# A change to a kernel

A Trainium2 kernel in Tile for eight cores. Each change is traced through the code before it is run; then its result is given, and at the end why.

## The inputs

From the reference program:

~~~python
kernel_name = 'mk_adj_resnorm_d1_adj_r2_ec4b5b'
_drawn_inputs = setup_float32
def setup_float32(seed: int=0):
    np.random.seed(seed)
    _w = jnp.asarray
    def _rec_inputs():
        import jax
        import jax.numpy as jnp
        _gk = jax.random.key(0)
        x = -0.0005207 + 1.001 * jax.random.normal(jax.random.fold_in(_gk, 1), (4096, 128), jnp.float32)
        _a = jax.random.bernoulli(jax.random.fold_in(_gk, 2), 0.00195312, (4096, 4096))
        _a = jnp.logical_or(_a, jnp.swapaxes(_a, -1, -2))
        _a = jnp.logical_or(_a, jnp.eye(4096, dtype=bool))
        _af = _a.astype(jnp.float32)
        _af = _af * jax.random.uniform(jax.random.fold_in(_gk, 3), (4096, 4096), jnp.float32, 0.05, 1)
        adj = _af
        return (x, adj)
    x, adj = _rec_inputs()
    def _L0_gnn_setup():
        import jax, jax.numpy as jnp
        import numpy as np
        N = 4096
        D = 128
        L = 3
        def _cxin_conv(x, a, eps, W, b):
            ax = a @ x
            h = ax + (1.0 + eps[0]) * ax
            for i in range(L):
                h = jax.nn.relu(h @ W[i].T + b[i])
            return h
        key = jax.random.key(0)
        ks = jax.random.split(key, 8)
        s = 1.0 / np.sqrt(D)
        return {'x1': jax.random.normal(ks[0], (N, D), jnp.float32), 'x2': jax.random.normal(ks[1], (N, D), jnp.float32), 'G1': jax.random.uniform(ks[2], (N, N), jnp.float32), 'G2': jax.random.uniform(ks[3], (N, N), jnp.float32), 'eps1': jnp.zeros((1,), jnp.float32), 'eps2': jnp.zeros((1,), jnp.float32), 'W1': jax.random.normal(ks[4], (L, D, D), jnp.float32) * s, 'b1': jnp.zeros((L, D), jnp.float32), 'W2': jax.random.normal(ks[5], (L, D, D), jnp.float32) * s, 'b2': jnp.zeros((L, D), jnp.float32), 'Wm': jax.random.normal(ks[6], (D, 2 * D), jnp.float32) * (1.0 / np.sqrt(2 * D)), 'bm': jnp.zeros((D,), jnp.float32)}
    _L0_gnn_all = _L0_gnn_setup()
    _L0_gnn_in = {k: v for k, v in _L0_gnn_all.items() if k in ('x2', 'eps1', 'eps2', 'W1', 'b1', 'W2', 'b2', 'Wm', 'bm')}
    del _L0_gnn_all
    return {'x': x, 'adj': adj, 'L0_gnn_x2': _L0_gnn_in['x2'], 'L0_gnn_eps1': _L0_gnn_in['eps1'], 'L0_gnn_eps2': _L0_gnn_in['eps2'], 'L0_gnn_W1': _L0_gnn_in['W1'], 'L0_gnn_b1': _L0_gnn_in['b1'], 'L0_gnn_W2': _L0_gnn_in['W2'], 'L0_gnn_b2': _L0_gnn_in['b2'], 'L0_gnn_Wm': _L0_gnn_in['Wm'], 'L0_gnn_bm': _L0_gnn_in['bm']}
def setup_float32(seed=0):
    import zlib
    import numpy as np
    out = dict(_drawn_inputs(seed))
    spreads = {'L0_gnn_b1': (0.0, 0.1), 'L0_gnn_b2': (0.0, 0.1), 'L0_gnn_bm': (0.0, 0.1)}
    factors = {}
    for name, (base, spread) in spreads.items():
        noise = np.random.default_rng([zlib.crc32(name.encode()), seed]).standard_normal(out[name].shape)
        drawn = base * np.exp(spread * noise) if base else spread * noise
        out[name] = jnp.asarray(drawn.astype(out[name].dtype))
    for name, factor in factors.items():
        out[name] = (out[name] * factor).astype(out[name].dtype)
    return out
def setup_inputs():
    return {k: jnp.asarray(v).astype(jnp.bfloat16) for k, v in setup_float32(0).items()}
~~~

## The kernel

This version passes the check below.

~~~python
import concourse.bass as bass
import concourse.tile as tile
from concourse import mybir
from concourse.libnrt import (
    PhysicalAddress,
    get_dma_mask_from_physical,
    logical_to_physical_core_id,
)
from concourse.masks import make_identity
BF = mybir.dt.bfloat16
F32 = mybir.dt.float32
ACT = mybir.ActivationFunctionType
ALU = mybir.AluOpType
EPS = 1e-5
ROWS = 512
KW = 2048
CHUNKS = [(0, 1024), (1024, 1024)]
BLOCKS = [("P", 0, 256), ("P", 256, 256), ("O", 0, 256), ("O", 256, 128), ("O", 384, 128)]
OWN = BLOCKS[2:]
MAIN = [
    ("P", 0, 0, 128), ("P", 0, 128, 128), ("P", 0, 256, 256),
    ("O", 0, 0, 256), ("O", 0, 256, 256),
    ("P", 1, 0, 256), ("P", 1, 256, 256),
    ("O", 1, 0, 256), ("O", 1, 256, 128), ("O", 1, 384, 128),
]
LOADS = [
    ("A", "P", 0, 0, 128), ("A", "P", 0, 128, 128), ("A", "P", 0, 256, 256),
    ("A", "O", 0, 0, 256), ("A", "O", 0, 256, 256),
    ("X", 1, 0), ("A", "P", 1, 0, 512), "W",
    ("A", "O", 1, 0, 256), ("A", "O", 1, 256, 256), "R",
]
SPLIT = [False, True, True]
EVERY = [3, 3, 3]
LOOK = 8
PREP_AT = 31
WARM = 9
ET = mybir.EngineType
def input_shard_spec():
    return {"adj": (("core_a", "core_b"), "hbm"), "L0_gnn_x2": ("hbm", None)}
def kernel(tc, ins, outs):
    nc = tc.nc
    x, adj = ins["x"], ins["adj"]
    x2 = ins["L0_gnn_x2"]
    eps1, eps2 = ins["L0_gnn_eps1"], ins["L0_gnn_eps2"]
    W1, b1 = ins["L0_gnn_W1"], ins["L0_gnn_b1"]
    W2, b2 = ins["L0_gnn_W2"], ins["L0_gnn_b2"]
    Wm, bm = ins["L0_gnn_Wm"], ins["L0_gnn_bm"]
    out = outs[0]
    def target(arm, rank):
        dst = PhysicalAddress.from_phys(
            logical_to_physical_core_id(arm.logical - arm.logical % 8 + rank, arm.node_id_4)
        )
        return dst, get_dma_mask_from_physical(arm.pa.phys, dst.phys)
    with (
        tc.sbuf_pool(name="const", bufs=1) as const,
        tc.sbuf_pool(name="big", bufs=1) as big,
        tc.psum_pool(name="acc", bufs=1) as accp,
        tc.psum_pool(name="ps", bufs=3) as psp,
    ):
        zero = const.tile([128, 512], BF, name="zero")
        nc.vector.memset(zero[:], 0.0)
        epsc = const.tile([128, 1], F32, name="epsc")
        nc.vector.memset(epsc[:], EPS)
        ones = const.tile([1, 128], BF, name="ones")
        nc.vector.memset(ones[:], 1.0)
        ident = const.tile([128, 128], BF, name="ident")
        make_identity(nc, ident[:])
        X = [
            [big.tile([128, cw // 128, 128], BF, name=f"X{ci}_{br}") for br in range(2)]
            for ci, (_, cw) in enumerate(CHUNKS)
        ]
        A = {}
        wn = const.tile([128, 8, 128], BF, name="wn")
        def load_x(ci, br, eng, off):
            c0, cw = CHUNKS[ci]
            src = (x, x2)[br][bass.ds(off + c0, cw), :] if br == 0 else x2[c0 : c0 + cw, :]
            eng.dma_start(out=X[ci][br][:], in_=src.rearrange("(p k) d -> p k d", p=128))
        def load_a(who, ci, r0, nr, off):
            c0, cw = CHUNKS[ci]
            seg = cw // 4
            t = big.tile([128, nr // 32, seg], BF, name=f"A{who}{ci}_{r0}")
            A.setdefault((who, ci), []).append((r0, nr, t))
            for a in range(4):
                nc.sync.dma_start(
                    out=t[32 * a : 32 * a + 32],
                    in_=adj[bass.ds(off + r0, nr), c0 + a * seg : c0 + (a + 1) * seg].rearrange(
                        "(i p) f -> p i f", p=32
                    ),
                )
        def load_w():
            nc.sync.dma_start(
                out=wn[:, 0:3], in_=W1.rearrange("l o i -> (l o) i").rearrange("(p k) i -> p k i", k=3)
            )
            nc.sync.dma_start(
                out=wn[:, 3:6], in_=W2.rearrange("l o i -> (l o) i").rearrange("(p k) i -> p k i", k=3)
            )
            nc.sync.dma_start(out=wn[:, 6:8], in_=Wm.rearrange("o (h i) -> o h i", h=2))
        with tc.manual_schedule(engines={ET.PE, ET.DVE, ET.Activation, ET.SP}):
            load_x(0, 1, nc.scalar, 0)
            load_x(1, 1, nc.scalar, 0)
            ppid = nc.gpsimd.partition_id()
            load_x(0, 0, nc.gpsimd, (ppid % 2) * KW)
            pid = nc.sync.partition_id()
            half = pid % 2
            where = {"O": half * ROWS, "P": ROWS - half * ROWS}
            xr = [const.tile([128, nr // 128, 128], BF, name=f"xr{i}") for i, (_, _, nr) in enumerate(OWN)]
            for item in LOADS:
                if item == "W":
                    load_w()
                elif item == "R":
                    for i, (_, r0, nr) in enumerate(OWN):
                        nc.sync.dma_start(
                            out=xr[i][:],
                            in_=x[bass.ds(pid * ROWS + r0, nr), :].rearrange("(p k) d -> p k d", p=128),
                        )
                elif item[0] == "X":
                    load_x(*item[1:], nc.sync, half * KW)
                else:
                    load_a(*item[1:], where[item[1]])
            wps = psp.tile([128, 512], F32, name="wps", tag="m")
            for _ in range(WARM):
                nc.tensor.matmul(wps[:], zero[:, 0:128], zero[:], start=True, stop=True)
            warm = const.tile([128, 1], F32, name="warm")
            nc.scalar.activation(warm[:], epsc[:], ACT.Sqrt)
            bn = const.tile([8, 128], BF, name="bn")
            nc.gpsimd.dma_start(out=bn[0:3], in_=b1[:, :])
            nc.gpsimd.dma_start(out=bn[3:6], in_=b2[:, :])
            bm4 = const.tile([1, 4, 128], BF, name="bm4")
            nc.gpsimd.dma_start(out=bm4[:], in_=bm[:].unsqueeze(0).unsqueeze(0).to_broadcast([1, 4, 128]))
            ep = const.tile([128, 2], BF, name="ep")
            nc.gpsimd.dma_start(out=ep[:, 0:1], in_=eps1[:].unsqueeze(0).to_broadcast([128, 1]))
            nc.gpsimd.dma_start(out=ep[:, 1:2], in_=eps2[:].unsqueeze(0).to_broadcast([128, 1]))
            recv = [const.tile([128, 7, nr // 128, 128], BF, name=f"recv{i}") for i, (_, _, nr) in enumerate(OWN)]
            for r in recv:
                nc.gpsimd.memset(r[:], 0.0)
            part = [const.tile([128, 2, 256], BF, name=f"part{i}") for i in range(2)]
            mine = [const.tile([128, 2, 256], BF, name=f"mine{i}") for i in range(2)]
            wT = const.tile([128, 8, 128], BF, name="wT")
            bT = const.tile([128, 6], F32, name="bT")
            e2 = const.tile([128, 2], F32, name="e2")
            def prep():
                for h in range(2):
                    pw = psp.tile([128, 3, 128], BF, name="pw", tag="m")
                    for k in range(3):
                        nc.tensor.transpose(pw[:, k], wn[:, 3 * h + k], ident[:])
                    nc.scalar.copy(
                        wT[:, 3 * h : 3 * h + 3].rearrange("i l o -> i (l o)").rearrange("i (p k) -> i k p", k=3),
                        pw[:],
                    )
                pm = psp.tile([128, 3, 128], BF, name="pm", tag="m")
                for k in range(2):
                    nc.tensor.transpose(pm[:, k], wn[:, 6 + k], ident[:])
                nc.tensor.transpose(pm[:, 2, 0:6], bn[0:6], ident[0:6, 0:6])
                nc.scalar.copy(wT[:, 6:8], pm[:, 0:2])
                nc.scalar.copy(bT[:], pm[:, 2, 0:6])
                nc.scalar.activation(e2[:], ep[:], ACT.Copy, bias=2.0)
            tags = ["fin0", "fin1", "acc0", "acc1", "acc2"]
            acc = [
                accp.tile([128, 512], F32, name=f"acc{i}", tag=tags[i])[:, 0 : 2 * nr].rearrange(
                    "p (b i q) -> p b i q", b=2, q=32
                )
                for i, (_, _, nr) in enumerate(BLOCKS)
            ]
            started = [False] * len(BLOCKS)
            T = {}
            def transp(who, ci, r0, nr, b):
                nb, ni = CHUNKS[ci][1] // 256, nr // 32
                (src,) = [
                    t[:, (r0 - a0) // 32 : (r0 - a0) // 32 + ni] for a0, n, t in A[who, ci] if a0 <= r0 and r0 + nr <= a0 + n
                ]
                A32 = src.rearrange("p i f -> p (i f)").bitcast(F32)
                A32 = A32.rearrange("p (i j b) -> p i b j", i=ni, b=nb)
                t = big.tile([128, ni, 32, 2], BF, name=f"T{who}{ci}_{r0}_{b}")
                t32 = t[:].rearrange("p i q t -> p (i q t)").bitcast(F32).rearrange("p (i q) -> p i q", i=ni)
                nc.vector.transpose(t32, A32[:, :, b, :])
                T[who, ci, r0, b] = t
            def mm(who, ci, r0, nr, b, brs):
                t = T[who, ci, r0, b]
                for tt in range(2):
                    for br in brs:
                        for i, (w, s0, snr) in enumerate(BLOCKS):
                            lo, hi = max(r0, s0), min(r0 + nr, s0 + snr)
                            if w != who or lo >= hi:
                                continue
                            i0, n = (lo - r0) // 32, (hi - lo) // 32
                            o0 = (lo - s0) // 32
                            nc.tensor.matmul(
                                acc[i][:, br, o0 : o0 + n],
                                X[ci][br][:, b * 2 + tt, :],
                                t[:, i0 : i0 + n, :, tt],
                                start=not started[i],
                                stop=who == "P" and ci == 1 and b == 3 and tt == 1 and br == 1 and hi == s0 + snr,
                            )
                            started[i] = True
            def add(i):
                _, s0, snr = OWN[i]
                for br in range(2):
                    nc.tensor.matmul(
                        acc[2 + i][:, br],
                        ident[:],
                        mine[s0 // 256][:, br, s0 % 256 : s0 % 256 + snr],
                        start=False,
                        stop=br == 1,
                    )
            Y = {}
            def mlp(i, split):
                _, r0, nr = OWN[i]
                nk = nr // 128
                fin = accp.tile([128, 512], F32, name=f"fin{i}", tag="acc0" if i == 2 else f"fin{i}")
                fin = fin[:, 0:nr].rearrange("p (k d) -> p k d", d=128)
                nc.tensor.matmul(fin, ident[:], xr[i][:], start=True, stop=False)
                nc.tensor.matmul(fin, ones[:], bm4[:, 0:nk], start=False, stop=False)
                h = []
                for br in range(2):
                    t = const.tile([128, nr], BF, name=f"h{i}_{br}_0")
                    src = acc[2 + i][:, br].rearrange("p i q -> p (i q)")
                    if br == 0 or not split:
                        nc.scalar.activation(t[:], src, ACT.Copy, scale=e2[:, br : br + 1])
                    else:
                        nc.vector.tensor_scalar(t[:], src, e2[:, br : br + 1], None, ALU.mult)
                    h.append(t)
                yield
                for l in range(3):
                    for br in range(2):
                        p = psp.tile([128, nr], F32, name=f"mm{i}_{br}", tag="m")
                        nc.tensor.matmul(p[:], wT[:, 3 * br + l], h[br][:], start=True, stop=True)
                        t = const.tile([128, nr], BF, name=f"h{i}_{br}_{l + 1}")
                        bias = bT[:, 3 * br + l : 3 * br + l + 1]
                        if br == 0 or not split:
                            nc.scalar.activation(t[:], p[:], ACT.Relu, bias=bias)
                        else:
                            nc.vector.tensor_scalar(t[:], p[:], bias, 0.0, ALU.add, ALU.max)
                        h[br] = t
                    yield
                for br in range(2):
                    hv = h[br][:].rearrange("p (r k) -> p k r", k=nk)
                    for k in range(nk):
                        nc.tensor.matmul(
                            fin[:, k], hv[:, k], wT[:, 6 + br], start=False, stop=(br == 1 and k == nk - 1)
                        )
                st = const.tile([128, nk, 6], F32, name=f"st{i}")
                mv = const.tile([128, nk, 2], F32, name=f"mv{i}")
                for k in range(nk):
                    nc.vector.bn_stats(st[:, k], fin[:, k])
                for k in range(nk):
                    nc.vector.bn_aggr(mv[:, k], st[:, k])
                sd = const.tile([128, nk], F32, name=f"sd{i}")
                nc.scalar.activation(sd[:], mv[:, :, 1], ACT.Sqrt, bias=epsc[:])
                yield
                rs = const.tile([128, nk], F32, name=f"rs{i}")
                nc.vector.reciprocal(rs[:], sd[:])
                y = const.tile([128, nk, 128], BF, name=f"y{i}")
                for k in range(nk):
                    nc.vector.tensor_scalar(
                        y[:, k], fin[:, k], mv[:, k, 0:1], rs[:, k : k + 1], ALU.subtract, ALU.mult
                    )
                Y[i] = y
                yield
            steps = []
            for n, (who, ci, r0, nr) in enumerate(MAIN):
                bs = range(CHUNKS[ci][1] // 256)
                if n:
                    steps += [(who, ci, r0, nr, b, (0, 1)) for b in bs]
                else:
                    steps += [(who, ci, r0, nr, b, (br,)) for br in (1, 0) for b in bs]
            done = set()
            def ahead(s):
                for q in steps[s : s + LOOK + 1]:
                    if q[:5] not in done:
                        done.add(q[:5])
                        transp(*q[:5])
            def exchange():
                with tc.collective(
                    replica_groups=[list(range(8))], shared_outs=[m[:] for m in mine], sems=2,
                    alternate_barrier_sems=True,
                ) as cc:
                    for arm in tc.SwitchCoreId([mybir.EngineType.Pool], n=512):
                        dst, mask = target(arm, (arm.logical % 8) ^ 1)
                        for i in range(2):
                            cc.remote_dma(
                                mine[i][:],
                                part[i][:],
                                remote_sem=cc.sems[i],
                                pid=dst.pnc,
                                routing_id=dst.rid,
                                dma_engine_mask=mask,
                            )
                        for i in range(2):
                            cc.wait_inc(cc.sems[i], 16, acquire=[mine[i][:]])
            live = []
            for s, st_ in enumerate(steps):
                ahead(s)
                mm(*st_)
                if s == PREP_AT:
                    prep()
                for g in list(live):
                    g[1] += 1
                    if g[1] % g[2] == 0 and next(g[0], "end") == "end":
                        live.remove(g)
                who, ci, r0, nr, b, brs = st_
                for i, (w, s0, snr) in enumerate(BLOCKS):
                    if (w, s0 + snr) != (who, r0 + nr) or ci != 1 or b != 3:
                        continue
                    if w == "P":
                        nc.scalar.copy(part[i][:], acc[i].rearrange("p b i q -> p b (i q)"))
                        if i == 1:
                            exchange()
                    else:
                        add(i - 2)
                        g = [mlp(i - 2, SPLIT[i - 2]), 0, EVERY[i - 2]]
                        next(g[0])
                        live.append(g)
            while live:
                for g in list(live):
                    if next(g[0], "end") == "end":
                        live.remove(g)
        with tc.collective(
            replica_groups=[list(range(8))], shared_outs=[r[:] for r in recv], sems=len(OWN),
            alternate_barrier_sems=True,
        ) as cc:
            cc.wait_entry_barrier(synchronizes=[r[:] for r in recv])
            for arm in tc.SwitchCoreId([mybir.EngineType.Pool], n=512):
                rank = arm.logical % 8
                dst, mask = target(arm, 0)
                for i in range(len(OWN)):
                    if rank:
                        cc.remote_dma(
                            recv[i][:, rank - 1],
                            Y[i][:],
                            remote_sem=cc.sems[i],
                            pid=dst.pnc,
                            routing_id=dst.rid,
                            dma_engine_mask=mask,
                        )
                    else:
                        cc.wait_inc(cc.sems[i], 3 * 16 + 4 * 8, acquire=[recv[i][:]])
        ov = out.rearrange("(r n) d -> r n d", r=8)
        def store(eng, i, own):
            _, r0, nr = OWN[i]
            if own:
                eng.dma_start(out=out[r0 : r0 + nr].rearrange("(p k) d -> p (k d)", p=128), in_=Y[i][:].rearrange("p k d -> p (k d)"))
            else:
                eng.dma_start(
                    out=ov[1:8, r0 : r0 + nr].rearrange("r (p k) d -> p r (k d)", p=128),
                    in_=recv[i][:].rearrange("p r k d -> p r (k d)"),
                )
        with tc.manual_schedule(engines={ET.Activation, ET.SP}):
            store(nc.sync, 0, True)
            store(nc.sync, 1, True)
            store(nc.sync, 0, False)
            store(nc.scalar, 2, True)
            store(nc.sync, 1, False)
            store(nc.scalar, 2, False)
~~~

## The check

Each version is built for the chip and then run in the instruction-level simulator with its race detector on. The run must end, and the outputs must be finite and agree with the reference within bounds. A version can fail by a data race, a semaphore race, a deadlock, NaN or inf, wrong values, a read of memory that it has not written, or a refusal by the build. The simulator fills memory that was never written with NaN and refuses most reads of bytes that still belong to an earlier tile. Tile gives a tile its slot at its first write; tiles of one tag take their slots in the order in which the code first writes them, while other ready work may be reordered; a deadlock over slots is found when the kernel is built.

## Change 1, to the kernel above

~~~diff
--- before.py
+++ after.py
@@ -18,22 +18,25 @@
 BLOCKS = [("P", 0, 256), ("P", 256, 256), ("O", 0, 256), ("O", 256, 128), ("O", 384, 128)]
 OWN = BLOCKS[2:]
 MAIN = [
-    ("P", 0, 0, 128), ("P", 0, 128, 128), ("P", 0, 256, 256),
-    ("O", 0, 0, 256), ("O", 0, 256, 256),
+    ("P", 0, 0, 256), ("P", 0, 256, 256),
+    ("O", 0, 0, 256),
     ("P", 1, 0, 256), ("P", 1, 256, 256),
-    ("O", 1, 0, 256), ("O", 1, 256, 128), ("O", 1, 384, 128),
+    ("O", 1, 0, 256),
+    ("O", 0, 256, 128), ("O", 1, 256, 128),
+    ("O", 0, 384, 128), ("O", 1, 384, 128),
 ]
 LOADS = [
-    ("A", "P", 0, 0, 128), ("A", "P", 0, 128, 128), ("A", "P", 0, 256, 256),
-    ("A", "O", 0, 0, 256), ("A", "O", 0, 256, 256),
-    ("X", 1, 0), ("A", "P", 1, 0, 512), "W",
-    ("A", "O", 1, 0, 256), ("A", "O", 1, 256, 256), "R",
+    ("A", 2, "P", 0, 0, 256), ("X", 0, 0), ("A", 2, "P", 0, 256, 256),
+    ("A", 2, "O", 0, 0, 256),
+    ("X", 1, 0), ("A", 2, "P", 1, 0, 256), ("A", 2, "P", 1, 256, 256),
+    ("A", 1, "O", 1, 0, 256), "W",
+    ("A", 1, "O", 0, 256, 256), ("A", 1, "O", 1, 256, 256), "R",
 ]
-SPLIT = [False, True, True]
+ENGS = ["AA", "VV", "AV"]
 EVERY = [3, 3, 3]
 LOOK = 8
 PREP_AT = 31
-WARM = 9
+WARM = 11
 ET = mybir.EngineType
 def input_shard_spec():
     return {"adj": (("core_a", "core_b"), "hbm"), "L0_gnn_x2": ("hbm", None)}
@@ -75,15 +78,16 @@
             c0, cw = CHUNKS[ci]
             src = (x, x2)[br][bass.ds(off + c0, cw), :] if br == 0 else x2[c0 : c0 + cw, :]
             eng.dma_start(out=X[ci][br][:], in_=src.rearrange("(p k) d -> p k d", p=128))
-        def load_a(who, ci, r0, nr, off):
+        def load_a(who, ci, r0, nr, queues):
             c0, cw = CHUNKS[ci]
             seg = cw // 4
             t = big.tile([128, nr // 32, seg], BF, name=f"A{who}{ci}_{r0}")
             A.setdefault((who, ci), []).append((r0, nr, t))
             for a in range(4):
-                nc.sync.dma_start(
+                eng, off = queues[a % len(queues)]
+                eng.dma_start(
                     out=t[32 * a : 32 * a + 32],
-                    in_=adj[bass.ds(off + r0, nr), c0 + a * seg : c0 + (a + 1) * seg].rearrange(
+                    in_=adj[bass.ds(off[who] + r0, nr), c0 + a * seg : c0 + (a + 1) * seg].rearrange(
                         "(i p) f -> p i f", p=32
                     ),
                 )
@@ -98,11 +102,13 @@
         with tc.manual_schedule(engines={ET.PE, ET.DVE, ET.Activation, ET.SP}):
             load_x(0, 1, nc.scalar, 0)
             load_x(1, 1, nc.scalar, 0)
-            ppid = nc.gpsimd.partition_id()
-            load_x(0, 0, nc.gpsimd, (ppid % 2) * KW)
             pid = nc.sync.partition_id()
             half = pid % 2
-            where = {"O": half * ROWS, "P": ROWS - half * ROWS}
+            ahalf = nc.scalar.partition_id() % 2
+            where = [
+                (nc.sync, {"O": half * ROWS, "P": ROWS - half * ROWS}),
+                (nc.scalar, {"O": ahalf * ROWS, "P": ROWS - ahalf * ROWS}),
+            ]
             xr = [const.tile([128, nr // 128, 128], BF, name=f"xr{i}") for i, (_, _, nr) in enumerate(OWN)]
             for item in LOADS:
                 if item == "W":
@@ -116,7 +122,7 @@
                 elif item[0] == "X":
                     load_x(*item[1:], nc.sync, half * KW)
                 else:
-                    load_a(*item[1:], where[item[1]])
+                    load_a(*item[2:], where[: item[1]])
             wps = psp.tile([128, 512], F32, name="wps", tag="m")
             for _ in range(WARM):
                 nc.tensor.matmul(wps[:], zero[:, 0:128], zero[:], start=True, stop=True)
@@ -203,7 +209,7 @@
                         stop=br == 1,
                     )
             Y = {}
-            def mlp(i, split):
+            def mlp(i, engs):
                 _, r0, nr = OWN[i]
                 nk = nr // 128
                 fin = accp.tile([128, 512], F32, name=f"fin{i}", tag="acc0" if i == 2 else f"fin{i}")
@@ -214,7 +220,7 @@
                 for br in range(2):
                     t = const.tile([128, nr], BF, name=f"h{i}_{br}_0")
                     src = acc[2 + i][:, br].rearrange("p i q -> p (i q)")
-                    if br == 0 or not split:
+                    if engs[br] == "A":
                         nc.scalar.activation(t[:], src, ACT.Copy, scale=e2[:, br : br + 1])
                     else:
                         nc.vector.tensor_scalar(t[:], src, e2[:, br : br + 1], None, ALU.mult)
@@ -226,7 +232,7 @@
                         nc.tensor.matmul(p[:], wT[:, 3 * br + l], h[br][:], start=True, stop=True)
                         t = const.tile([128, nr], BF, name=f"h{i}_{br}_{l + 1}")
                         bias = bT[:, 3 * br + l : 3 * br + l + 1]
-                        if br == 0 or not split:
+                        if engs[br] == "A":
                             nc.scalar.activation(t[:], p[:], ACT.Relu, bias=bias)
                         else:
                             nc.vector.tensor_scalar(t[:], p[:], bias, 0.0, ALU.add, ALU.max)
@@ -307,7 +313,7 @@
                             exchange()
                     else:
                         add(i - 2)
-                        g = [mlp(i - 2, SPLIT[i - 2]), 0, EVERY[i - 2]]
+                        g = [mlp(i - 2, ENGS[i - 2]), 0, EVERY[i - 2]]
                         next(g[0])
                         live.append(g)
             while live:
~~~

### Trace

1. The hunks in order.
- `MAIN`: ten entries regrouped. The first is now `("P", 0, 0, 256)`, and O rows 0-255 finish before O rows 256-511 start. This touches the step list and the order of writes to the five `acc` banks.
- `LOADS`: A items gain a queue count, `("X", 0, 0)` moves onto SP, `("A","P",1,...)` becomes two tiles, and `"W"` moves.
- `SPLIT` becomes `ENGS`, and `WARM` goes from 9 to 11. `PREP_AT = 31`, `EVERY` and `LOOK = 8` are unchanged context.
- `load_a`: a `queues` list replaces `off`, and pieces alternate over SP and Activation.
- The Pool `partition_id` and its load of `X[0][0]` go; `ahalf` on Activation and a two-entry `where` come in.
- The call site becomes `load_a(*item[2:], where[: item[1]])`.
- `mlp(i, engs)`: the engine is chosen per branch, in two places and at the caller.

2. `MAIN` as a step list. Entry 0 gives two branches times four b, which is 8 steps (0-7). Each other entry gives four:
- P0/256: 8-11; O0/0: 12-15; P1/0: 16-19; P1/256: 20-23; O1/0: 24-27.
- O0/256: 28-31; O1/256: 32-35; O0/384: 36-39; O1/384: 40-43.

The total is 44, as before, since the old list also has ten entries.

3. Are the accumulation flags right under the new order? Block P0's first matmul is step 0, br 1, tt 0, with `start=not started[0]` true. It clears the written bits of the bank. Branch 0 first arrives at step 4 without start, finds its columns clear and overwrites, as the Trainium skill's PSUM page describes for disjoint columns. Block P1 starts at 8, O0 at 12, O1 at 28 and O2 at 36, each in its own bank. For P, stop falls at ci 1, b 3, at steps 19 and 23, which are the last P steps of those blocks. For O, stop comes from `add`. Closed.

4. Does each block end after both of its chunks? The test `ci != 1 or b != 3` fires at s=19 (P0), 23 (P1), 27 (O0), 35 (O1) and 43 (O2). Chunk 0 for those rows lies at 0-7, 8-11, 12-15, 28-31 and 36-39, always earlier. `exchange()` is called at s=23, before the first `add(0)` at s=27, so `mine` has its writer first in the code. Nothing is lost here.

5. What does the body at s=27 need? After `add(0)` the loop creates `mlp(0, "AA")` and runs `next(g[0])` at once. That first section issues the two `fin` matmuls from `xr[0]`, `ones` and `bm4`, whose writers are all traced earlier. Then, with `engs[0] == "A"`, it issues
`nc.scalar.activation(t[:], src, ACT.Copy, scale=e2[:, br : br + 1])`.
Who writes `e2`? The only writer is the last line of `prep()`: `nc.scalar.activation(e2[:], ep[:], ACT.Copy, bias=2.0)`. The loop calls it under `if s == PREP_AT`, which is s=31.

6. Could `prep()` have been traced earlier by another route? It has one call, at s=31, so at s=27 it has not run. In the old list O0's last step was the eighth entry, steps 32-35, so `mlp(0)` began at s=35, after prep. The new list moves that to 27 and leaves 31 in place. Activation is in the `manual_schedule` engine set, so its instructions keep code order: both `e2` reads of `mlp(0)` stand ahead of the `e2` write. Dependencies follow traced accesses, so the read has no earlier writer to wait for, and the later write can only be ordered behind the read.

7. Does the same happen for the other prep products? The generator joins `live` at the end of s=27. At s=28, 29 and 30 its counter becomes 1, 2 and 3; `3 % 3 == 0`, so at s=30 the l=0 section runs. It issues `matmul(p, wT[:, 3*br], h[br])` and `bias = bT[:, 3*br : 3*br+1]`. Both `wT` and `bT` are written only in `prep()` at s=31. These are two more tiles read before their first write, on PE and Activation. The next section, l=1, runs at s=33, after prep.

8. Load call shapes. `("A", 2, "P", 0, 0, 256)` gives `item[2:] = ("P",0,0,256)` and `queues` of two, with a=0..3 alternating SP, Activation, SP, Activation. `off[who]` is a dict lookup with keys O and P, both present. With count 1 all four pieces go on SP. `("X", 0, 0)` gives `load_x(0, 0, nc.sync, half*KW)`, the same source as the Pool load, and all four `X` tiles still get written. Plain copies from SP and Activation are legal HWDGE use on the Trainium skill's DMA page.

9. Does `(src,) = [...]` still find exactly one tile? `A["P",1]` holds (0,256) and (256,256), each matching one entry. `A["O",0]`'s (256,256) serves r0=256 and r0=384 with nr=128, slices 0:4 and 4:8. `A["O",1]` serves likewise. Each request has one hit, and T names differ by r0 and b. Total A and T columns are unchanged, so space is not in question.

10. `ENGS`: for i=1, "VV" sends branch 0 to `tensor_scalar` too, with one PSUM tensor input, an SBUF pointer scalar and a bf16 SBUF output. VectorE may read PSUM and a [P,1] pointer scalar. `WARM` adds only two complete matmuls on `wps`. Tag reuse: `fin0` follows acc[0], last read by the part copy at s=19; `fin2` follows acc[2], read in `mlp(0)`'s first section. Both readers stand earlier in code than the new first write.

11. Weighing: the early reads of `e2`, then `wT` and `bT`, are fixed by the trace order and independent of timing. The first met is `e2` as the scale of `h0_0_0`: bytes nobody has written, in a tile that has not yet had its first write. A build-time complaint or a slot cycle from a tile read before its first write is the smaller alternative; NaN spreading would be the same cause seen later. The forecast is a read of memory never written.

Verdict before the run: it reads memory that it has not written, or goes out of bounds (chance of passing: 2 in 100).

### Result

The version read memory that it had not written, or went out of bounds.

~~~text
concourse.bass_interp.WorkerFailure: Worker process crashed during simulation: 3 (exit code 1), 4 (exit code 1), 7 (exit code 1)
Worker 3 raised RuntimeError: Attempt to read data for sbuf tensor e2_215 (id: 39) accessed memory that's uninitialized
(The other workers' errors are in this exception's `raised`, and on stderr.)
~~~

## Trying a fix

Step 5 found this fault, and step 7 its companions. In worker 3's line, tensor `e2_215` (id 39) is `e2`, read at step 27 while `PREP_AT = 31` writes it later. Tracing `prep()` no later than 27 also covers `wT` and `bT`; 27 moves it least.

~~~diff
--- before.py
+++ after.py
@@ -36,5 +36,5 @@
 EVERY = [3, 3, 3]
 LOOK = 8
-PREP_AT = 31
+PREP_AT = 27
 WARM = 11
 ET = mybir.EngineType
~~~

At s=27 the loop body calls `prep()` before `add(0)` and `mlp(0)`, so `e2`, `wT` and `bT` all have their writers ahead of every reader. The loads of `wn`, `bn` and `ep` are traced earlier. The three `m` tiles of `prep()` are each copied out, so no slot cycle arises. What remains is a fault hidden behind the first, in the two-queue loads or the reordered banks; the trace found none. Chance of passing: 92 in 100.

The patched version passed the check.

The pass confirms that calling `prep()` at s=27 cures the fault; the other hunks passed only together with it, and the patched version was not run on a chip. No part of the change is lost. Given up are the matmul steps 28 to 31 that used to stand before `prep()` in PE order. Calling `prep()` at an earlier step, such as 23, would also put it first.

## Why change 1 failed

The deciding rule comes from the code: in `manual_schedule` Activation keeps the code order, and a read traced before any writer has nothing to wait for. In the first kernel O0 ended at s=35, four steps after `prep()`, and that order protected the reads. A run on the chip would go wrong too: by the code, the scale would be whatever bytes lay in the tile (not run).

The trace in hindsight. Steps 5 and 6 decided it and hold. The recount agrees: 8 steps for the first entry and four for each of the other nine give 44, and block ends fall at 19, 23, 27, 35 and 43. The early reads that step 7 found at s=30 are gone from the patched version as well, where `prep()` runs at s=27. The result settles the doubt in step 11: the build accepted the kernel and the simulator stopped at the read.

To carry over. When a change reorders a step list, recompute the step at which each consumer first runs and compare it with every fixed step index that triggers a producer, such as `PREP_AT` here.
